# Graph network layer: neighbour sums, MLP, edge attention with segment softmax

A Trainium2 kernel in Tile, and a series of changes to it. Each change is traced through the code, then its result is given.

Edges lie as 1563 columns of 128, taken four columns a group: `g_rows` transposes the source ids on the TensorEngine, `g_same` compares them, `g_sum` adds equal-source rows by matmul, and `g_add` scatter-adds each column's results from the GpSimd queue into one of four DRAM tables. The four stages run one iteration apart, while the generators `side`, `norm` and `spread` slip weight setup, a destination histogram, one-hot matrices and edge windows between the groups. The tables are then read back, passed through two dense layers, and written as node rows to `ztab`. The first `N0` nodes get their attention softmax from a segmented scan over sorted edges, the others from one-hot matrices streamed back from `opd`, `ptd` and `hdd`. The tile framework derives all waits from the order in which the code touches tiles, and DMAs on the sync queue keep their written order through the group phase.

## The inputs

The reference program's inputs, by name, type and shape:

~~~text
x: float32 [12500, 64]
src: int32 [200000]
dst: int32 [200000]
edge_attr_2: float32 [200000, 2]
edge_attr_64: float32 [200000, 64]
L0_gnn_u: float32 [1, 64]
L0_gnn_W1: float32 [128, 128]
L0_gnn_b1: float32 [128]
L0_gnn_W2: float32 [128, 64]
L0_gnn_b2: float32 [64]
L1_gnn_W_fc: float32 [64, 64]
L1_gnn_W_attn: float32 [1, 386]
L1_gnn_W_edge: float32 [2, 2]
L1_gnn_W_e2n: float32 [64, 2]
L1_gnn_W_m1: float32 [64, 64]
L1_gnn_W_m2: float32 [64, 64]
~~~

## The kernel

This version passes the check below. Parts that the changes do not touch are left out, as marked.

~~~python
from contextlib import ExitStack
import numpy as np
import concourse.bass as bass
import concourse.tile as tile
from concourse import mybir
from concourse._compat import with_exitstack
from concourse.masks import make_identity
F32 = mybir.dt.float32
F16 = mybir.dt.float16
BF16 = mybir.dt.bfloat16
F8 = mybir.dt.float8e4
I32 = mybir.dt.int32
AF = mybir.ActivationFunctionType
ALU = mybir.AluOpType
AX = mybir.AxisListType
PSUM = bass.MemoryType.PSUM
DRAM = bass.MemoryType.DRAM
P = 128
N = 12500
E = 200000
D = 64
H = 98
NP = P * H
T = 1563
EP = P * T
NTAB = NP + P
KT = 4
G4 = 4
C0 = 4
NEG = -1.0e38
MAGIC = 12582912.0
EPS = 1e-5
WN = 5
WG = 16
SG = WN * WG
R = 96
GB = R // WG
WB = 4
NBLK = 7
H1 = -(-(N - NBLK * R * WN) // P)
H2 = H - H1
N0 = P * H1
WC = WN * H
C1 = 32
ECAP = E * N0 // N + 1250
TA = -(-ECAP // P)
EPA = P * TA
GR = 8
ELOW = (E * N0 // N - 1250) // GR * GR
NR = (E - ELOW) // GR + 1
PADW = P + GR
COST_H, COST_O, COST_D = 0.16, 0.65, 0.65
RATE = 2.3
W0 = 261
R1 = 68
DBG = 1
WSC = 1024.0
def bc(ap, shape):
    return ap.to_broadcast(list(shape))
@with_exitstack
def gnn_kernel(ctx, tc, x, src, dstx, ea2, ea64, W1, b1, W2, b2, WfcT, wattn, Wedge, We2nT, Wm1, Wm2, pw, out,
               dbg=None):
    nc = tc.nc
    V, S, PE, PL, SY = nc.vector, nc.scalar, nc.tensor, nc.gpsimd, nc.sync
    cp = ctx.enter_context(tc.tile_pool(name="const", bufs=1))
    dr = ctx.enter_context(tc.tile_pool(name="dram", bufs=1, space=DRAM))
    def nodes(t):
        return (t[:N0, :].rearrange("(p h) f -> p h f", p=P), t[N0:NP, :].rearrange("(p h) f -> p h f", p=P))
    def part(views, c0, c1):
        return views[0][:, c0:c1, :] if c1 <= H1 else views[1][:, c0 - H1 : c1 - H1, :]
    tabs = [dr.tile([NTAB, 65], F32, name=f"tab{k}") for k in range(KT)]
    ztab = dr.tile([NTAB, 66], F32, name="ztab")
    etab = dr.tile([NTAB, 1], F32, name="etab")
    dE = dr.tile([EP + NP, 1], F32, name="dE")
    states = dr.tile([EPA + P, R1], F32, name="states")
    srcw = dr.tile([NR, P], I32, name="srcw")
    ea2w = dr.tile([NR, 2 * P], F32, name="ea2w")
    recd = dr.tile([NBLK * R, 4 * P], F32, name="recd")
    opd = dr.tile([NBLK * R // WB, P, WB * P // 4], F32, name="opd")
    ptd = dr.tile([NBLK * R // WB, P, WB * P // 4], F32, name="ptd")
    hdd = dr.tile([NBLK * R // 2, P, 2 * WC // 4], F32, name="hdd")
    numt = dr.tile([NTAB, 65], F32, name="numt")
    attt = dr.tile([NTAB, 2], F32, name="attt")
    fst = dr.tile([NTAB, R1], F32, name="fst")
    tabv = [nodes(t) for t in tabs]
    zv, ev_ = nodes(ztab), nodes(etab)
    zs = cp.tile([P, H, 66], F32, name="zs")
    hT = cp.tile([P, NBLK, R], BF16, name="hT")
    cnt = cp.tile([P, H], F32, name="cnt")
    deg = cp.tile([P, H, 2], F32, name="deg")
    dsc = cp.tile([P, H1], I32, name="dsc")
    fin = cp.tile([P, H1], I32, name="fin")
    has = cp.tile([P, H1], F32, name="has")
    xn = cp.tile([P, H, D], F32, name="xn")
    NC0 = -(-T // W0)
    bad = cp.tile([P, NC0 + 1 + 2 * NBLK], F32, name="bad")
    badi = cp.tile([1, 1], I32, name="badi")
    V.memset(bad, 0.0)
    mid = ExitStack()
    mp = mid.enter_context(tc.tile_pool(name="mid", bufs=1))
    xbt = mp.tile([D, H, P], F32, name="xbt")
    l0 = ExitStack()
    l0.enter_context(tc.manual_schedule(engines={mybir.EngineType.SP}))
    lp = l0.enter_context(tc.tile_pool(name="l0", bufs=1))
    srci = lp.tile([P, T], I32, name="srci")
    sv0 = src[:EP].rearrange("(p t) -> p t", p=P)
    T0 = 64
    SY.dma_start(srci[:, :T0], sv0[:, :T0])
    pwt = cp.tile([P, 2], F32, name="pwt")
    SY.dma_start(pwt, pw)
    zero = zs.rearrange("p h f -> p (h f)")
    NZ = NTAB * 65 // P
    ZP = 20
    V.memset(zero[:, : NZ // ZP + 1], 0.0)
    def clear(k, c0, c1):
        tv = tabs[k].rearrange("(p h) f -> p (h f)", p=P)
        for c in range(c0, c1):
            a, b = NZ * c // ZP, NZ * (c + 1) // ZP
            SY.dma_start(tv[:, a:b], zero[:, : b - a])
    NX = 12
    xbufs = [lp.tile([P, C0, 66], F32, name=f"xb{i}") for i in range(NX)]
    ea = ea64.rearrange("p (t f) -> p t f", f=D)
    def load(c):
        if c * C0 < T:
            w = min(C0, T - c * C0)
            SY.dma_start(xbufs[c % NX][:, :w, :D], ea[:, c * C0 : c * C0 + w, :])
    load(0)
    clear(0, 0, ZP)
    load(1)
    clear(1, 0, ZP)
    load(2)
    load(3)
    clear(2, 0, ZP)
    load(4)
    load(5)
    load(6)
    clear(3, 0, ZP)
    for c in range(7, NX - 1):
        load(c)
    for c in range(T0, T, 375):
        SY.dma_start(srci[:, c : min(c + 375, T)], sv0[:, c : min(c + 375, T)])
    tab_of = [0] * 3 + [0, 1] * 2 + [0, 1, 2] * 2
    tab_of += [t % KT for t in range(T - len(tab_of))]
    ident = cp.tile([P, P], F32, name="ident")
    make_identity(nc, ident)
    tp = cp.tile([P, 1], F32, name="tp")
    PL.iota(tp, pattern=[[0, 1]], base=0, channel_multiplier=1, allow_small_or_imprecise_dtypes=True)
    io = cp.tile([P, P], F32, name="io")
    PL.iota(io, pattern=[[1, P]], base=0, channel_multiplier=0, allow_small_or_imprecise_dtypes=True)
    io490 = cp.tile([P, WC], F16, name="io490")
    PL.iota(io490, pattern=[[1, WC]], base=0, channel_multiplier=0, allow_small_or_imprecise_dtypes=True)
    for t in xbufs:
        V.memset(t[:, :, 64:65], 1.0)
        V.tensor_copy(t[:, :, 65:66], bc(pwt[:, None, 0:1], [P, C0, 1]))
    srcf = lp.tile([P, T], F32, name="srcf")
    V.tensor_copy(srcf[:, :T0], srci[:, :T0])
    trash = cp.tile([P, 1], F32, name="trash")
    V.tensor_scalar(trash, tp, float(NP), None, op0=ALU.add)
    iob = cp.tile([P, P], BF16, name="iob")
    V.tensor_copy(iob, io)
    idb = cp.tile([P, P], BF16, name="idb")
    V.tensor_copy(idb, ident)
    eps = cp.tile([P, 1], F32, name="eps")
    V.memset(eps, EPS)
    b2b = cp.tile([P, D], F32, name="b2b")
    w1s = cp.tile([P, P], F32, name="w1s")
    b1s = cp.tile([P, 1], F32, name="b1s")
    w2s = cp.tile([P, D], F32, name="w2s")
    wz = cp.tile([P, 67], F32, name="wz")
    vb = cp.tile([P, 2], F32, name="vb")
    mb = cp.tile([P, 2, D], F32, name="mb")
    mv = cp.tile([2, 2, D], F32, name="mv")
    w2c = cp.tile([P, D], F32, name="w2c")
    b2c = cp.tile([P, D], F32, name="b2c")
    def weights(wp_, ps0):
        SY.dma_start(b2b, bc(b2[None, :], [P, D]))
        SY.dma_start(w1s, W1)
        SY.dma_start(b1s, b1[:, None])
        SY.dma_start(w2s, W2)
        V.memset(wz, 0.0)
        V.memset(wz[D:, 66:67], 1.0 / D)
        SY.dma_start(wz[:D, :D], WfcT)
        blks = wp_.tile([D, 6], F32, name="blks")
        SY.dma_start(blks, wattn[0, : 6 * D].rearrange("(k f) -> f k", f=D))
        we = wp_.tile([2, 1], F32, name="we")
        SY.dma_start(we, wattn[0, 6 * D :][:, None])
        wed = wp_.tile([2, 2], F32, name="wed")
        SY.dma_start(wed, Wedge)
        we2 = wp_.tile([2, D], F32, name="we2")
        SY.dma_start(we2, We2nT)
        wm = wp_.tile([D, 2, D], F32, name="wm")
        SY.dma_start(wm[:, 0, :], Wm1)
        SY.dma_start(wm[:, 1, :], Wm2)
        yield 0.0
        yield 3.0
        red = wp_.tile([P, 2], F32, name="red")
        V.tensor_reduce(red[:, 0:1], w2s, axis=AX.X, op=ALU.add)
        V.tensor_scalar(red[:, 0:1], red[:, 0:1], 1.0 / D, None, op0=ALU.mult)
        V.tensor_scalar(w2c, w2s, red[:, 0:1], None, op0=ALU.subtract)
        V.tensor_reduce(red[:, 1:2], b2b, axis=AX.X, op=ALU.add)
        V.tensor_scalar(red[:, 1:2], red[:, 1:2], 1.0 / D, None, op0=ALU.mult)
        V.tensor_scalar(b2c, b2b, red[:, 1:2], None, op0=ALU.subtract)
        yield 1.0
        pt = ps0.tile([P, 512], F32, name="ptx")
        PE.transpose(pt[:D, :D], wz[:D, :D], ident[:D, :D])
        wfn = wp_.tile([D, D], F32, name="wfn")
        V.tensor_copy(wfn, pt[:D, :D])
        yield 3.0
        pq = ps0.tile([P, 512], F32, name="ptx")
        PE.matmul(pq[:D, 0:1], wfn, blks[:, 0:1], start=True, stop=True)
        PE.matmul(pq[:D, 1:2], wfn, blks[:, 3:4], start=True, stop=True)
        V.tensor_copy(wz[:D, D : D + 2], pq[:D, 0:2])
        yield 3.0
        pr = ps0.tile([P, 512], F32, name="ptx")
        PE.matmul(pr[:, 0:2], bc(we, [2, P]), wed, start=True, stop=True)
        PE.matmul(pr[:, 64:128], bc(wed[:, 0:1], [2, P]), we2, start=True, stop=True)
        PE.matmul(pr[:, 128:192], bc(wed[:, 1:2], [2, P]), we2, start=True, stop=True)
        V.tensor_copy(vb, pr[:, 0:2])
        V.tensor_copy(mb.rearrange("p a b -> p (a b)"), pr[:, 64:192])
        yield 3.0
        pw_ = ps0.tile([P, 512], F32, name="ptx")
        for k in range(2):
            PE.matmul(pw_[:2, k * D : (k + 1) * D], blks[:, k + 1 :: 3], wm[:, k, :], start=True, stop=True)
        V.tensor_copy(mv.rearrange("p a b -> p (a b)"), pw_[:2, : 2 * D])
        yield 3.0
    dpf = lp.tile([P, T], BF16, name="dpf")
    dhf = lp.tile([P, T], F32, name="dhf")
    wp = l0.enter_context(tc.tile_pool(name="l0w", bufs=3))
    wq = l0.enter_context(tc.tile_pool(name="win", bufs=1))
    psr = l0.enter_context(tc.tile_pool(name="psr", bufs=2, space=PSUM))
    psy = l0.enter_context(tc.tile_pool(name="psy", bufs=2, space=PSUM))
    psh = l0.enter_context(tc.tile_pool(name="psh", bufs=1, space=PSUM))
    psx = l0.enter_context(tc.tile_pool(name="psx", bufs=3, space=PSUM))
    def place(pp, hh, v, tmp):
        m, b = tmp
        V.tensor_scalar(m, v, float(N0), None, op0=ALU.is_ge)
        V.tensor_scalar(b, v, 1.0 / H2, (0.5 - N0) / H2 - 0.5, op0=ALU.mult, op1=ALU.add)
        V.tensor_scalar(b, b, MAGIC, MAGIC, op0=ALU.add, op1=ALU.subtract)
        V.tensor_scalar(hh, v, 1.0 / H1, 0.5 / H1 - 0.5, op0=ALU.mult, op1=ALU.add)
# ... lines 240 to 243 left out
        V.scalar_tensor_tensor(v, hh, -float(H1), v, op0=ALU.mult, op1=ALU.add)
        V.tensor_scalar(hh, hh, float(H1 - H2), float(H1 - N0), op0=ALU.mult, op1=ALU.add)
        V.tensor_tensor(hh, hh, m, op=ALU.mult)
        V.tensor_tensor(v, v, hh, op=ALU.add)
        V.scalar_tensor_tensor(v, b, -float(H2), v, op0=ALU.mult, op1=ALU.add)
    hist = psh.tile([P, 512], F32, name="hist")
    def side():
        yield from weights(wq, psx)
        for c in list(range(0, H1, 8)) + list(range(H1, H, 8)):
            e = min(c + 8, H1 if c < H1 else H)
            SY.dma_start(xn[:, c:e, :], part(nodes(x), c, e))
        for c in range(0, T, W0):
            w = min(W0, T - c)
            di = wq.tile([P, W0 + 1], I32, name="di0")
            a = dstx[c : c + 1]
            SY.dma_start(di[:, : w + 1], bass.AP(tensor=a.tensor, offset=a.offset, ap=[[T, P], [1, w + 1]]))
            vx = wq.tile([P, W0 + 1], F32, name="plx")
            v = vx[:, 1:]
            m, b, hh, pp = (wq.tile([P, W0], F32, name=f"pl{i}") for i in range(4))
            V.tensor_copy(vx[:, : w + 1], di[:, : w + 1])
# ... lines 264 to 266 left out
            V.tensor_copy(dpf[:, c : c + w], pp[:, :w])
            V.tensor_copy(dhf[:, c : c + w], v[:, :w])
            yield 5.0
        for t in range(T):
            op = wp.tile([P, P], BF16, name="op")
            V.tensor_scalar(op, iob, dpf[:, t : t + 1], None, op0=ALU.is_equal)
            oh = wp.tile([P, 2, H], BF16, name="oh")
            S.activation(oh[:, 0, :], iob[:, :H], AF.Abs, bias=dhf[:, t : t + 1], scale=-1.0)
            S.activation(oh[:, 1, :], oh[:, 0, :], AF.Relu, bias=1.0, scale=-1.0)
            PE.matmul(hist[:, :H], op, oh[:, 1, :], start=(t == 0), stop=(t == T - 1))
            yield COST_H
        V.tensor_copy(cnt, hist[:, :H])
        tot = wq.tile([P, 4], F32, name="tot")
        V.tensor_reduce(tot[:, 0:1], cnt[:, :H1], axis=AX.X, op=ALU.add)
        V.tensor_reduce(tot[:, 1:2], cnt[:, H1:], axis=AX.X, op=ALU.add)
        tri = wq.tile([P, 2, P], F32, name="tri")
# ... lines 283 to 285 left out
        pb = psx.tile([P, 512], F32, name="ptx")
# ... lines 287 to 290 left out
        ends = wq.tile([P, H], F32, name="ends")
        ones = wq.tile([P, H], F32, name="ones")
# ... lines 293 to 297 left out
        el = wq.tile([P, 1], F32, name="el")
        V.memset(el, float(E))
        S.dma_start(etab[NP:, :], el)
        f = wq.tile([P, H1], F32, name="f")
        V.tensor_scalar(f, ends[:, :H1], -1.0, 0.0, op0=ALU.add, op1=ALU.max)
        V.tensor_scalar(fin, f, float(EPA - 1), None, op0=ALU.min)
        none = wq.tile([P, H1], F32, name="none")
        PL.iota(none, pattern=[[1, H1]], base=EP, channel_multiplier=H1, allow_small_or_imprecise_dtypes=True)
# ... lines 306 to 313 left out
        for b in range(NBLK):
            n0 = N0 + b * R * WN
            en = wq.tile([R, 6], F32, name="en", bufs=2)
            S.dma_start(en[:, 0:1], etab[n0 - 1 : n0 - 1 + R * WN, :].rearrange("(r w) o -> r (w o)", w=WN)[:, 0:1])
            S.dma_start(en[:, 1:], etab[n0 : n0 + R * WN, :].rearrange("(r w) o -> r (w o)", w=WN))
            wr = wq.tile([R, 2], F32, name="wr", bufs=2)
# ... lines 320 to 326 left out
            ri = wq.tile([R, 1], I32, name="ri", bufs=2)
            V.tensor_scalar(ri, wr[:, 0:1], float(NR - 1), None, op0=ALU.min)
            sw = wq.tile([R, P], I32, name="sw")
            PL.indirect_dma_start(out=sw, out_offset=None, in_=srcw, in_offset=bass.IndirectOffsetOnAxis(ap=ri, axis=0))
            ew = wq.tile([R, 2 * P], F32, name="ew")
            PL.indirect_dma_start(out=ew, out_offset=None, in_=ea2w, in_offset=bass.IndirectOffsetOnAxis(ap=ri, axis=0))
            yield 1.0
            rec = wq.tile([R, 4, P], F32, name="rec")
# ... lines 335 to 344 left out
            pl = [wq.tile([R, P], F32, name=f"w{i}") for i in range(5)]
# ... lines 346 to 352 left out
            px = psx.tile([P, 512], F32, name="ptx")
            for i, a in enumerate((2, 0, 3)):
                PE.transpose(px[:, i * R : (i + 1) * R], pl[a], ident[:R, :R])
            pT = wq.tile([P, R], F32, name="pT", bufs=2)
            S.copy(pT, px[:, :R])
            S.copy(hT[:, b, :], px[:, R : 2 * R])
            cT = wq.tile([P, R], F32, name="cT", bufs=2)
            S.copy(cT, px[:, 2 * R : 3 * R])
            yield 4.0
            for i0 in range(0, R, WB):
                os = wq.tile([P, WB, P], F8, name="os", bufs=3)
                ps = wq.tile([P, WB, P], F8, name="ps", bufs=3)
                for i in range(WB):
                    V.tensor_scalar(os[:, i, :], iob, pT[:, i0 + i : i0 + i + 1], None, op0=ALU.is_equal, saturate=False)
                px = psx.tile([P, 512], F32, name="ptx")
                for i in range(WB):
                    PE.matmul(px[:, i * P : (i + 1) * P], os[:, i, :], idb, start=True, stop=True)
                S.copy(ps.rearrange("p a b -> p (a b)"), px[:, : WB * P], saturate=False)
                k = (b * R + i0) // WB
                S.dma_start(opd[k], os.rearrange("p a b -> p (a b)").bitcast(F32))
                S.dma_start(ptd[k], ps.rearrange("p a b -> p (a b)").bitcast(F32))
                yield COST_O
                for i in range(0, WB, 2):
                    hd = wq.tile([P, 2 * WC], F8, name="hd8", bufs=3)
                    for j in range(2):
                        V.tensor_scalar(hd[:, j * WC : (j + 1) * WC], io490, cT[:, i0 + i + j : i0 + i + j + 1], None,
                                        op0=ALU.is_equal, saturate=False)
                    S.dma_start(hdd[(b * R + i0 + i) // 2], hd.bitcast(F32))
                    yield COST_D
        bm = wq.tile([P, 2], F32, name="bm")
        V.tensor_reduce(bm[:, 0:1], bad, axis=AX.X, op=ALU.max)
        px = psx.tile([P, 512], F32, name="ptx")
# ... lines 385 to 387 left out
    LNW = 7
    def norm():
        for c0 in range(0, H, LNW):
            w = LNW
            xs = xn[:, c0 : c0 + w, :]
            mn = wp.tile([P, w], F32, name="ln_m", bufs=2)
            V.tensor_reduce(mn, xs, axis=AX.X, op=ALU.add)
            V.tensor_scalar(mn, mn, 1.0 / D, None, op0=ALU.mult)
            xc = wp.tile([P, w, D], F32, name="ln_c", bufs=2)
            V.tensor_tensor(xc, xs, bc(mn[:, :, None], [P, w, D]), op=ALU.subtract)
            sq = wp.tile([P, w, D], F32, name="ln_s", bufs=2)
            S.activation(sq, xc, AF.Square)
            yield 1.5
            vr = wp.tile([P, w], F32, name="ln_v", bufs=2)
# ... lines 402 to 408 left out
            for j in range(0, w, 4):
                k = min(4, w - j)
                pt = psx.tile([P, 512], F32, name="ptx")
                for i in range(k):
                    PE.transpose(pt[:D, i * P : (i + 1) * P], xc[:, j + i, :], ident)
                S.copy(xbt[:, c0 + j : c0 + j + k, :].rearrange("p h n -> p (h n)"), pt[:D, : k * P])
    def spread():
        z1 = wq.tile([P, 256], F32, name="z1")
        V.memset(z1, 0.0)
        SY.dma_start(ztab[NP:, :], z1[:, :66])
        SY.dma_start(states[EPA:, :], z1[:, :R1])
        left = NP - N0 - NBLK * R * WN
        if left > 0:
            SY.dma_start(numt[NP - left : NP, :], z1[:left, :65])
            SY.dma_start(attt[NP - left : NP, :], z1[:left, :2])
        dv = dE[:EPA, :].rearrange("(p t) o -> p (t o)", p=P)
        for c in range(0, TA, 256):
            w = min(256, TA - c)
            SY.dma_start(dv[:, c : c + w], z1[:, :w])
        yield
        step = 256
        for r in range(0, NR, step):
            n = min(step, NR - r)
            a = src[ELOW + GR * r : ELOW + GR * r + 1]
            SY.dma_start(srcw[r : r + n, :], bass.AP(tensor=a.tensor, offset=a.offset, ap=[[GR, n], [1, P]]))
# ... lines 434 to 436 left out
            yield
    groups = [(t, min(G4, T - t)) for t in range(0, T, G4)]
    NGR = len(groups)
    sides = side()
    norms = norm()
    spr = spread()
    kept = {}
    def g_rows(g):
        t0, w = groups[g]
        pr = psr.tile([P, G4, P], F32, name="pr")
        for i in range(w):
            PE.transpose(pr[:, i, :], bc(srcf[:, t0 + i : t0 + i + 1], [P, P]), ident)
        kept[g, "r"] = pr
    def g_same(g):
        t0, w = groups[g]
        pr = kept.pop((g, "r"))
        same = wp.tile([P, G4, P], F32, name="same")
        V.tensor_tensor(same[:, :w], pr[:, :w], bc(srcf[:, t0 : t0 + w, None], [P, w, P]), op=ALU.is_equal)
        kept[g, "s"] = same
    def g_sum(g):
        t0, w = groups[g]
        same = kept.pop((g, "s"))
        xb = xbufs[(t0 // C0) % NX]
        py = psy.tile([P, G4, 66], F32, name="py")
        for i in range(w):
            PE.matmul(py[:, i, :], same[:, i, :], xb[:, (t0 + i) % C0, :], start=True, stop=True)
        y = wp.tile([P, G4, 66], F32, name="y", bufs=5)
        S.copy(y[:, :w].rearrange("p a b -> p (a b)"), py[:, :w].rearrange("p a b -> p (a b)"))
        kept[g, "y"] = y
    def g_add(g):
        t0, w = groups[g]
        y = kept.pop((g, "y"))
        ix = wp.tile([P, G4], F32, name="ix", bufs=4)
        V.tensor_scalar(ix[:, :w], y[:, :w, 65], pwt[:, 1:2], None, op0=ALU.is_lt)
        V.scalar_tensor_tensor(ix[:, :w], srcf[:, t0 : t0 + w], trash, ix[:, :w], op0=ALU.subtract, op1=ALU.mult)
        ixi = wp.tile([P, G4], I32, name="ixi", bufs=5)
        V.tensor_scalar(ixi[:, :w], ix[:, :w], trash, None, op0=ALU.add)
        for i in range(w):
            PL.indirect_dma_start(
                out=tabs[tab_of[t0 + i]], out_offset=bass.IndirectOffsetOnAxis(ap=ixi[:, i : i + 1], axis=0),
                in_=y[:, i, :65], in_offset=None, compute_op=ALU.add)
    owed = 0.0
    done_side = done_norm = False
    for gi in range(NGR + 3):
        for lag, f in ((0, g_rows), (1, g_same), (2, g_sum), (3, g_add)):
            if 0 <= gi - lag < NGR:
                f(gi - lag)
        if gi + NX - 1 - 2 < NGR and gi >= 2:
            load(gi - 2 + NX - 1)
        if gi >= 10:
            next(spr, None)
        if 6 <= gi < 10:
            c = T0 + 375 * (gi - 6)
            V.tensor_copy(srcf[:, c : min(c + 375, T)], srci[:, c : min(c + 375, T)])
        if gi < 10:
            continue
        owed += RATE
        while owed > 0 and not (done_side and done_norm):
            if not done_norm and (gi % 12 == 11 or done_side) and gi > 24:
                for _ in range(2):
                    c = next(norms, None)
                    done_norm = c is None
                    owed -= c or 0.0
                if not done_side:
                    break
            elif not done_side:
                c = next(sides, None)
                done_side = c is None
                owed -= c or 0.0
            else:
                break
        if done_side:
            owed = 0.0
            print("side done", gi, NGR) if DBG and 0 else None
    for g in (sides, norms, spr):
# ... lines 512 to 515 left out
    tpool = m2.enter_context(tc.tile_pool(name="tabin", bufs=3))
    gp = m2.enter_context(tc.tile_pool(name="grp", bufs=3))
    psA = m2.enter_context(tc.tile_pool(name="psA", bufs=2, space=PSUM))
    psB = m2.enter_context(tc.tile_pool(name="psB", bufs=1, space=PSUM))
    psC = m2.enter_context(tc.tile_pool(name="psC", bufs=2, space=PSUM))
    psD = m2.enter_context(tc.tile_pool(name="psD", bufs=2, space=PSUM))
    psE = m2.enter_context(tc.tile_pool(name="psE", bufs=1, space=PSUM))
    scat = []
    ca = [(c, min(4, H1 - c)) for c in range(0, H1, 4)]
    cb = [(c, min(4, H - c)) for c in range(H1, H, 4)]
    cols = []
    while ca or cb:
        cols += ca[:2] + cb[:1]
        ca, cb = ca[2:], cb[1:]
    def st_load(g):
        c0, w = cols[g]
        parts = []
        for k in range(KT):
            tk = tpool.tile([P, 4, 65], F32, name=f"tk{k}")
            (SY if k % 2 == 0 else S).dma_start(tk[:, :w], part(tabv[k], c0, c0 + w))
            parts.append(tk)
        kept[g, "parts"] = parts
    def st_cat(g):
# ... lines 539 to 542 left out
        cat = gp.tile([P, 4, P], F32, name="cat")
# ... lines 544 to 546 left out
        pa = psA.tile([P, 512], F32, name="pa")
        for i in range(w):
            PE.transpose(pa[:, i * P : (i + 1) * P], cat[:, i, :], ident)
        h_ = gp.tile([P, 512], F32, name="h_")
        S.copy(h_[:, : w * P], pa[:, : w * P])
        kept[g, "h"] = h_
    def st_w1(g):
        c0, w = cols[g]
        n = w * P
        pb = psB.tile([P, 512], F32, name="pb")
        PE.matmul(pb[:, :n], w1s, kept.pop((g, "h"))[:, :n], start=True, stop=True)
        h1 = gp.tile([P, 512], F32, name="h1")
        S.activation(h1[:, :n], pb[:, :n], AF.Relu, bias=b1s)
        kept[g, "h1"] = h1
    def st_w2(g):
# ... lines 562 to 564 left out
        pc = psC.tile([P, 512], F32, name="pc")
        PE.matmul(pc[:D, :n], w2c, h1[:, :n], start=True, stop=True)
        px = psE.tile([P, 4, D], F32, name="px")
        for i in range(w):
            PE.matmul(px[:, i, :], h1[:, i * P : (i + 1) * P], w2s, start=True, stop=True)
        xc = gp.tile([D, 512], F32, name="xc")
        V.tensor_tensor(xc[:, :n], pc[:D, :n], xbt[:, c0 : c0 + w, :].rearrange("p h n -> p (h n)"), op=ALU.add)
        q = gp.tile([P, 512], F32, name="q")
        S.activation(q[:D, :n], xc[:, :n], AF.Relu)
        S.activation(q[D:, :n], xc[:, :n], AF.Square)
        V.tensor_tensor(xn[:, c0 : c0 + w, :], xn[:, c0 : c0 + w, :], bc(b2b[:, None, :], [P, w, D]), op=ALU.add)
        V.tensor_tensor(xn[:, c0 : c0 + w, :], xn[:, c0 : c0 + w, :], px[:, :w, :], op=ALU.add)
        kept[g, "q"] = q
    def st_z(g):
        c0, w = cols[g]
        q = kept.pop((g, "q"))
        pz = psD.tile([P, 4, P], F32, name="pz")
# ... lines 582 to 584 left out
        rs = gp.tile([P, 4], F32, name="rs")
# ... lines 586 to 596 left out
    NG = len(cols)
# ... lines 598 to 607 left out
    ep = ctx.enter_context(tc.tile_pool(name="edge", bufs=1))
    gt = ctx.enter_context(tc.tile_pool(name="gath", bufs=4))
    st = ctx.enter_context(tc.tile_pool(name="small", bufs=3))
    psf = ctx.enter_context(tc.tile_pool(name="psF", bufs=1, space=PSUM))
    src1 = src[:EPA].rearrange("(p t) -> p t", p=P)
    ea21 = ea2[: 2 * EPA].rearrange("(p t c) -> p t c", p=P, c=2)
    base = ep.tile([P, TA], F32, name="base")
    flag = ep.tile([P, TA], BF16, name="flag")
    sing = ep.tile([P, 4], F32, name="sing")
    fixi = ep.tile([P, 1], I32, name="fixi")
    kcol = ep.tile([P, 1], F32, name="kcol")
    carry = [ep.tile([P, R1], F32, name=f"carry{i}") for i in range(2)]
# ... lines 620 to 626 left out
    def fetch1(ci):
        if ci < len(chunks):
            t0, w = chunks[ci]
            si = gt.tile([P, C1], I32, name="si")
            SY.dma_start(si[:, :w], src1[:, t0 : t0 + w])
            e2 = gt.tile([P, C1, 2], F32, name="e2")
            SY.dma_start(e2[:, :w, :], ea21[:, t0 : t0 + w, :])
            ids[ci] = si, e2
    def gather(ci):
        if ci >= len(chunks):
            return
        t0, w = chunks[ci]
        g = gt.tile([P, C1 + 1, R1], F32, name="g")
        for i in range(w):
            PL.indirect_dma_start(
                out=g[:, i + 1, :66], out_offset=None, in_=ztab,
                in_offset=bass.IndirectOffsetOnAxis(ap=ids[ci][0][:, i : i + 1], axis=0))
        gs[ci] = g
# ... lines 645 to 647 left out
    ini = st.tile([P, 66], F32, name="ini", bufs=1)
    ine = st.tile([P, 1], F32, name="ine", bufs=1)
    d0 = st.tile([P, 1], I32, name="d0", bufs=1)
# ... lines 651 to 656 left out
    mq = mo.enter_context(tc.tile_pool(name="mom", bufs=1))
    mw = mo.enter_context(tc.tile_pool(name="momw", bufs=2))
    pm = mo.enter_context(tc.tile_pool(name="psM", bufs=1, space=PSUM))
    pmu = pm.tile([P, 512], F32, name="pmu")
    for h in range(H):
        PE.matmul(pmu[:2, :D], deg[:, h, :], zs[:, h, :D], start=(h == 0), stop=(h == H - 1))
    mu = mq.tile([2, D], F32, name="mu")
    S.activation(mu, pmu[:2, :D], AF.Copy, scale=1.0 / E)
    mub = mq.tile([P, D], F32, name="mub")
    pmb = pm.tile([P, 512], F32, name="pmb")
    PE.matmul(pmb[:, :D], bc(ident[:2, 1:2], [2, P]), mu, start=True, stop=True)
    V.tensor_copy(mub, pmb[:, :D])
    pk = pm.tile([P, 512], F32, name="pk")
    MB = 7
    for c0 in range(0, H, MB):
        sc = mw.tile([P, MB, 3, D], F32, name="sc")
# ... lines 673 to 679 left out
    ms = mq.tile([2, 3, D], F32, name="ms")
    S.activation(ms.rearrange("p a b -> p (a b)"), pk[:2, : 3 * D], AF.Copy, scale=1.0 / E)
    df_, mk = ms[:, 0, :], ms[:, 1:, :]
    dt = mq.tile([2, 2, D], F32, name="dt")
# ... lines 684 to 689 left out
    sg = mq.tile([2, 2, D], F32, name="sg")
# ... lines 691 to 698 left out
    ks = mq.tile([2, 1], F32, name="ks")
    V.tensor_reduce(ks, mk.rearrange("p a b -> p (a b)"), axis=AX.X, op=ALU.add)
    on1 = mq.tile([2, P], F32, name="on1")
# ... lines 702 to 704 left out
    s3 = ep.tile([P, 3, H], BF16, name="s3")
    sr = mq.tile([P, 2, H], F32, name="sr")
# ... lines 707 to 713 left out
    eq = mq.tile([P, TA], F32, name="eq")
    df = mq.tile([P, TA], F32, name="df")
    di = mq.tile([P, TA], I32, name="di")
    dpi = mq.tile([P, TA], I32, name="dpi")
# ... lines 718 to 727 left out
    lim = mq.tile([P, 4], F32, name="lim")
# ... lines 729 to 738 left out
    ap_ = win.enter_context(tc.tile_pool(name="amat", bufs=2))
    aw = win.enter_context(tc.tile_pool(name="aw", bufs=3))
    ar_ = win.enter_context(tc.tile_pool(name="arow", bufs=1))
    psg = win.enter_context(tc.tile_pool(name="psg", bufs=2, space=PSUM))
    psw = win.enter_context(tc.tile_pool(name="psw", bufs=3, space=PSUM))
    pso = win.enter_context(tc.tile_pool(name="pso", bufs=1, space=PSUM))
    pst = win.enter_context(tc.tile_pool(name="pst", bufs=1, space=PSUM))
    wts = {}
    def logits(b):
        sT = ar_.tile([P, R], F32, name="sT", bufs=2)
        junk = ar_.tile([P, H], BF16, name="junk")
        pend = []
        def select():
            i, g, j = pend.pop(0)
            V.scalar_tensor_tensor(junk, iob[:, :H], hT[:, b, i : i + 1], g[:, j * H : (j + 1) * H],
                                   op0=ALU.is_equal, op1=ALU.mult, accum_out=sT[:, i : i + 1])
        pts = {}
        def fetch(k):
            if k < R // WB:
                pts[k] = aw.tile([P, WB, P], F8, name="pts", bufs=4)
                SY.dma_start(pts[k].rearrange("p a b -> p (a b)").bitcast(F32), ptd[b * R // WB + k])
# ... lines 760 to 762 left out
        for i in range(R):
            j = i % WB
            if j == 0:
                fetch(i // WB + 2)
                g = psg.tile([P, 512], F32, name="pg")
            for k in range(3):
                PE.matmul(g[:, j * H : (j + 1) * H], pts[i // WB][:, j, :], s3[:, k, :], start=(k == 0), stop=(k == 2))
            pend.append((i, g, j))
            if len(pend) > 3:
# ... lines 772 to 776 left out
    def softmax(b):
        n0 = N0 + b * R * WN
        sT = wts.pop((b, "s"))
        rec = ar_.tile([R, 4, P], F32, name="rec1")
        SY.dma_start(rec.rearrange("r a e -> r (a e)"), recd[b * R : (b + 1) * R, :])
        d5 = ar_.tile([R, 2, WN], F32, name="d5", bufs=2)
        SY.dma_start(d5[:, 0, :], ztab[n0 : n0 + R * WN, 65:66].rearrange("(r w) o -> r (w o)", w=WN))
        V.tensor_scalar(d5[:, 0, :], d5[:, 0, :], kcol[:R], None, op0=ALU.add)
        ps = pst.tile([P, 512], F32, name="pst_")
        PE.transpose(ps[:R, :P], sT, ident)
        a = ar_.tile([R, P], F32, name="arow_a")
        V.tensor_tensor(a, ps[:R, :P], rec[:, 1, :], op=ALU.add)
        mk = ar_.tile([R, WN, P], F32, name="mk5")
        for w in range(WN):
            V.tensor_scalar(mk[:, w, :], rec[:, 0, :], float(w), None, op0=ALU.is_equal)
        tm = ar_.tile([R, WN, P], F32, name="tm5")
        t1 = ar_.tile([R, P], F32, name="arow_t")
# ... lines 794 to 802 left out
        V.tensor_tensor(a, a, t1, op=ALU.subtract)
        V.tensor_scalar(a, a, 0.0, None, op0=ALU.min)
        S.activation(a, a, AF.Exp)
        PE.transpose(ps[:, P : P + R], a, ident[:R, :R])
        w16 = ar_.tile([P, 2, R], F16, name="w16")
        wf = ar_.tile([P, 2, R], F32, name="wf", bufs=2)
        V.tensor_scalar(wf[:, 1, :], ps[:, P : P + R], WSC, None, op0=ALU.mult)
        V.tensor_copy(w16[:, 0, :], wf[:, 1, :])
        V.tensor_copy(wf[:, 0, :], w16[:, 0, :])
# ... lines 812 to 814 left out
        at = ar_.tile([R, WN, 2], F32, name="at", bufs=2)
# ... lines 816 to 820 left out
    def sums(b):
        wf = wts[b, "w"]
        ops = {}
        def fetch(k):
            if k < R // WB:
                ops[k] = aw.tile([P, WB, P], F8, name="ops", bufs=4)
                SY.dma_start(ops[k].rearrange("p a b -> p (a b)").bitcast(F32), opd[b * R // WB + k])
        hds = {}
        def fetchh(k):
            if k < R // 2:
                hds[k] = aw.tile([P, 2 * WC], F8, name="hds", bufs=5)
                SY.dma_start(hds[k].bitcast(F32), hdd[b * R // 2 + k])
# ... lines 833 to 835 left out
        fetchh(1)
        prep, pend = {}, []
        def product(i):
            W, hd = prep.pop(i)
            pw3 = psw.tile([P, 512], F32, name="pw3")
            for k in range(2):
                PE.matmul(pw3[:, :WC], W[:, k, :], hd, start=(k == 0), stop=(k == 1))
            pend.append((i, pw3))
        def evac():
            i, pw3 = pend.pop(0)
            q = i % WG
            if q == 0:
                wts["A"] = ap_.tile([P, H, SG], F32, name="A")
            A = wts["A"]
            S.copy(A[:, :, q * WN : (q + 1) * WN], pw3[:, :WC].rearrange("p (h w) -> p h w", w=WN))
            if q < WG - 1:
                return
            gg = (b * R + i) // WG
            po = pso.tile([P, 512], F32, name="po")
            def prod(h):
                PE.matmul(po[:SG, :65], A[:, h, :], zs[:, h, :65], start=(h == 0), stop=(h == H - 1))
            def outp():
                o = aw.tile([SG, 65], F32, name="onum")
                S.activation(o, po[:SG, :65], AF.Copy, scale=1.0 / WSC)
                SY.dma_start(numt[N0 + gg * SG : N0 + (gg + 1) * SG, :], o)
            for h in range(H):
                late.append(lambda h=h: prod(h))
            late.append(outp)
        for i in range(R + 4):
            if i < R:
                if i % WB == 0:
                    fetch(i // WB + 2)
                W = aw.tile([P, 2, P], F16, name="W", bufs=4)
                for k in range(2):
                    S.activation(W[:, k, :], ops[i // WB][:, i % WB, :], AF.Copy, scale=wf[:, k, i : i + 1])
                if i % 2 == 0:
                    fetchh(i // 2 + 2)
                prep[i] = W, hds[i // 2][:, i % 2 * WC : (i % 2 + 1) * WC]
# ... lines 874 to 882 left out
    def windows():
# ... lines 884 to 886 left out
        yield
        for b in range(NBLK):
            a = sums(b)
            c = logits(b + 1) if b + 1 < NBLK else iter(())
            for _ in a:
                next(c, None)
                yield
            for _ in c:
                pass
            if b + 1 < NBLK:
                softmax(b + 1)
                yield
        while late:
            late.pop(0)()
    NU = R + 1 + NBLK * R + NBLK - 1
# ... lines 902 to 908 left out
    def advance(frac):
        nonlocal made
        while made < NU * frac:
            if next(units, 0) == 0:
                break
            made += 1
    for ci, (t0, w) in enumerate(chunks):
# ... lines 916 to 921 left out
        u = st.tile([P, C1], F32, name="u")
# ... lines 923 to 925 left out
        att = st.tile([P, C1], F32, name="att")
        V.scalar_tensor_tensor(att[:, :w], u[:, :w], 0.01, u[:, :w], op0=ALU.mult, op1=ALU.max)
        M = st.tile([P, C1 + 1], F32, name="M")
        if mprev is None:
            V.memset(M[:, 0:1], NEG)
        else:
            V.tensor_copy(M[:, 0:1], mprev)
        V.tensor_tensor_scan(M[:, 1 : w + 1], flag[:, sl], att[:, :w], M[:, 0:1], op0=ALU.add, op1=ALU.max)
        mprev = M[:, w : w + 1]
        ar = st.tile([P, 2, C1 + 1], F32, name="ar")
# ... lines 936 to 939 left out
        ex = st.tile([P, 2, C1 + 1], F32, name="ex")
# ... lines 941 to 959 left out
    fp = ctx.enter_context(tc.tile_pool(name="fix", bufs=1))
    K = 67
    pf = psf.tile([P, 512], F32, name="pf")
    pt = pf[:, : 3 * P].rearrange("p (a b) -> p a b", a=3)
    fl = fp.tile([P, 1], F32, name="fl")
# ... lines 965 to 968 left out
    tr = fp.tile([K, 3, P], F32, name="tr")
    V.tensor_copy(tr.rearrange("p a b -> p (a b)"), pt[:K, :3, :].rearrange("p a b -> p (a b)"))
    mu_ = fp.tile([K, P + 1], F32, name="mu_")
    V.memset(mu_[:, 0:1], NEG)
    V.tensor_tensor_scan(mu_[:, 1:], tr[:, 2, :], tr[:, 1, :], NEG, op0=ALU.add, op1=ALU.max)
    fx = fp.tile([K, 2, P], F32, name="fx")
# ... lines 975 to 979 left out
    up = fp.tile([K, P + 1], F32, name="up")
# ... lines 981 to 985 left out
    rowf = fp.tile([P, R1], F32, name="rowf")
    PL.indirect_dma_start(out=rowf, out_offset=None, in_=states,
                          in_offset=bass.IndirectOffsetOnAxis(ap=fixi, axis=0))
    cf = fp.tile([P, 8], F32, name="cf")
# ... lines 990 to 999 left out
    op_ = ctx.enter_context(tc.tile_pool(name="outp", bufs=2))
    ov = (out[:N0, :].rearrange("(p h) f -> p h f", p=P), out[N0:NP, :].rearrange("(p h) f -> p h f", p=P))
    nv, av = nodes(numt), nodes(attt)
    def finish(c0, w, num, at, den):
        o = op_.tile([P, 7, D], F32, name="o")
        o2 = op_.tile([P, 7, D], F32, name="o2")
        V.tensor_tensor(o[:, :w], bc(at[:, :, 0:1], [P, w, D]), bc(mb[:, 0:1, :], [P, w, D]), op=ALU.mult)
        V.tensor_tensor(o2[:, :w], bc(at[:, :, 1:2], [P, w, D]), bc(mb[:, 1:2, :], [P, w, D]), op=ALU.mult)
        V.tensor_tensor(o[:, :w], o[:, :w], num, op=ALU.add)
        V.tensor_tensor(o[:, :w], o[:, :w], o2[:, :w], op=ALU.add)
        V.tensor_tensor(o[:, :w], o[:, :w], bc(den[:, :, None], [P, w, D]), op=ALU.mult)
        V.tensor_tensor(o[:, :w], o[:, :w], xn[:, c0 : c0 + w, :], op=ALU.add)
        SY.dma_start(part(ov, c0, c0 + w), o[:, :w])
    for c0 in range(H1, H, 7):
        w = min(7, H - c0)
        r = op_.tile([P, 7, 65], F32, name="rw")
        SY.dma_start(r[:, :w], part(nv, c0, c0 + w))
        a = op_.tile([P, 7, 2], F32, name="ra")
        SY.dma_start(a[:, :w], part(av, c0, c0 + w))
        rc = op_.tile([P, 7], F32, name="rcw")
# ... lines 1020 to 1022 left out
    for c0 in range(0, H1, 7):
        w = min(7, H1 - c0)
        r = op_.tile([P, 7, R1], F32, name="r")
# ... lines 1026 to 1028 left out
        rc = op_.tile([P, 7], F32, name="rc")
# ... lines 1030 to 1032 left out
    with tc.If(nc.values_load(badi[0:1, 0:1], min_val=0, max_val=1)):
        with tc.tile_pool(name="any", bufs=2) as qp, tc.tile_pool(name="psAny", bufs=1, space=PSUM) as qs:
            z0 = qp.tile([P, 11, R1], F32, name="z0", bufs=1)
# ... lines 1036 to 1039 left out
            with tc.For_i(0, T, 1) as t:
                si = qp.tile([P, 2], I32, name="qsi")
                SY.dma_start(si[:, 0:1], sv0[:, bass.ds(t, 1)])
                SY.dma_start(si[:, 1:2], dstx[1:].rearrange("(p t) -> p t", p=P)[:, bass.ds(t, 1)])
                e2 = qp.tile([P, 1, 2], F32, name="qe2")
                SY.dma_start(e2, ea2[: 2 * EP].rearrange("(p t c) -> p t c", p=P, c=2)[:, bass.ds(t, 1), :])
                zr = qp.tile([P, 66], F32, name="qzr")
                PL.indirect_dma_start(out=zr, out_offset=None, in_=ztab,
                                      in_offset=bass.IndirectOffsetOnAxis(ap=si[:, 0:1], axis=0))
                zd = qp.tile([P, 66], F32, name="qzd")
                PL.indirect_dma_start(out=zd, out_offset=None, in_=ztab,
                                      in_offset=bass.IndirectOffsetOnAxis(ap=si[:, 1:2], axis=0))
                old = qp.tile([P, R1], F32, name="qold")
                PL.indirect_dma_start(out=old, out_offset=None, in_=fst,
                                      in_offset=bass.IndirectOffsetOnAxis(ap=si[:, 1:2], axis=0))
                a = qp.tile([P, 6], F32, name="qa")
# ... lines 1056 to 1061 left out
                pq = qs.tile([P, 512], F32, name="pq")
                PE.transpose(pq[:, :P], bc(a[:, 5:6], [P, P]), ident)
                PE.transpose(pq[:, P : 2 * P], bc(a[:, 0:1], [P, P]), ident)
                same = qp.tile([P, 2, P], F32, name="qsame")
# ... lines 1066 to 1069 left out
                new = qp.tile([P, R1], F32, name="qnew")
# ... lines 1071 to 1074 left out
                y = qp.tile([P, R1], F32, name="qy")
# ... lines 1076 to 1078 left out
                ps = qs.tile([P, 512], F32, name="pqs")
# ... lines 1080 to 1084 left out
            for c0 in list(range(0, H1, 7)) + list(range(H1, H, 7)):
                w = min(7, (H1 if c0 < H1 else H) - c0)
                r = qp.tile([P, 7, R1], F32, name="qr")
                SY.dma_start(r[:, :w], part(fv, c0, c0 + w))
                rc = qp.tile([P, 7], F32, name="qrc")
# ... lines 1090 to 1092 left out
_INS = ["x", "src", "dstx", "ea2", "ea64", "W1", "b1", "W2", "b2", "WfcT", "wattn", "Wedge", "We2nT", "Wm1", "Wm2", "pw"]
OUT = (NP, D)
# ... lines 1095 to 1112 left out
def kernel(**inputs):
# ... lines 1114 to 1118 left out
    for name in _INS:
        arrays[f"in_{name}"] = a[name]
        args.append(nc.dram_tensor(f"in_{name}", a[name].shape, mybir.dt.from_np(a[name].dtype), kind="ExternalInput").ap())
    args.append(nc.dram_tensor("out_0", OUT, F32, kind="ExternalOutput").ap())
# ... lines 1123 to 1127 left out
~~~

## The check

Each version is built for the chip and then run in the instruction-level simulator with its race detector on. The run must end, and the outputs must be finite and agree with the reference within bounds. A version can fail by a data race (a PSUM bank conflict among them), a semaphore race, a deadlock, NaN or inf, wrong values, a read of memory that it has not written, or a refusal by the build. The simulator fills memory that was never written with NaN and refuses most reads of bytes that still belong to an earlier tile. Tile gives a tile its slot at its first write; tiles of one tag take their slots in the order in which the code first writes them, while other ready work may be reordered; a deadlock over slots is found when the kernel is built.

## Change 1, to the kernel above

~~~diff
--- before.py
+++ after.py
@@ -76,9 +76,9 @@
     srcw = dr.tile([NR, P], I32, name="srcw")
     ea2w = dr.tile([NR, 2 * P], F32, name="ea2w")
     recd = dr.tile([NBLK * R, 4 * P], F32, name="recd")
-    opd = dr.tile([NBLK * R // WB, P, WB * P // 4], F32, name="opd")
-    ptd = dr.tile([NBLK * R // WB, P, WB * P // 4], F32, name="ptd")
-    hdd = dr.tile([NBLK * R // 2, P, 2 * WC // 4], F32, name="hdd")
+    opd = dr.tile([NBLK * R // WB, P, WB * P], F8, name="opd")
+    ptd = dr.tile([NBLK * R // WB, P, WB * P], F8, name="ptd")
+    hdd = dr.tile([NBLK * R // 2, P, 2 * WC], F8, name="hdd")
     numt = dr.tile([NTAB, 65], F32, name="numt")
     attt = dr.tile([NTAB, 2], F32, name="attt")
     fst = dr.tile([NTAB, R1], F32, name="fst")
@@ -260,6 +260,8 @@
             vx = wq.tile([P, W0 + 1], F32, name="plx")
             v = vx[:, 1:]
             m, b, hh, pp = (wq.tile([P, W0], F32, name=f"pl{i}") for i in range(4))
+            if c == 0:
+                V.tensor_copy(srcf[:, T0:], srci[:, T0:])
             V.tensor_copy(vx[:, : w + 1], di[:, : w + 1])
             V.scalar_tensor_tensor(m[:, :w], vx[:, :w], 0.0, v[:, :w], op0=ALU.add, op1=ALU.is_gt,
                                    accum_out=bad[:, c // W0 : c // W0 + 1])
@@ -369,15 +371,15 @@
                     PE.matmul(px[:, i * P : (i + 1) * P], os[:, i, :], idb, start=True, stop=True)
                 S.copy(ps.rearrange("p a b -> p (a b)"), px[:, : WB * P], saturate=False)
                 k = (b * R + i0) // WB
-                S.dma_start(opd[k], os.rearrange("p a b -> p (a b)").bitcast(F32))
-                S.dma_start(ptd[k], ps.rearrange("p a b -> p (a b)").bitcast(F32))
+                S.dma_start(opd[k], os.rearrange("p a b -> p (a b)"))
+                S.dma_start(ptd[k], ps.rearrange("p a b -> p (a b)"))
                 yield COST_O
                 for i in range(0, WB, 2):
-                    hd = wq.tile([P, 2 * WC], F8, name="hd8", bufs=3)
+                    hd = wq.tile([P, 2, WC], F8, name="hd8", bufs=3)
                     for j in range(2):
-                        V.tensor_scalar(hd[:, j * WC : (j + 1) * WC], io490, cT[:, i0 + i + j : i0 + i + j + 1], None,
+                        V.tensor_scalar(hd[:, j, :], io490, cT[:, i0 + i + j : i0 + i + j + 1], None,
                                         op0=ALU.is_equal, saturate=False)
-                    S.dma_start(hdd[(b * R + i0 + i) // 2], hd.bitcast(F32))
+                    S.dma_start(hdd[(b * R + i0 + i) // 2], hd.rearrange("p a b -> p (a b)"))
                     yield COST_D
         bm = wq.tile([P, 2], F32, name="bm")
         V.tensor_reduce(bm[:, 0:1], bad, axis=AX.X, op=ALU.max)
@@ -485,9 +487,6 @@
             load(gi - 2 + NX - 1)
         if gi >= 10:
             next(spr, None)
-        if 6 <= gi < 10:
-            c = T0 + 375 * (gi - 6)
-            V.tensor_copy(srcf[:, c : min(c + 375, T)], srci[:, c : min(c + 375, T)])
         if gi < 10:
             continue
         owed += RATE
@@ -507,7 +506,7 @@
                 break
         if done_side:
             owed = 0.0
-            print("side done", gi, NGR) if DBG and 0 else None
+            print("side done", gi, NGR) if DBG else None
     for g in (sides, norms, spr):
         for _ in g:
             pass
@@ -756,7 +755,7 @@
         def fetch(k):
             if k < R // WB:
                 pts[k] = aw.tile([P, WB, P], F8, name="pts", bufs=4)
-                SY.dma_start(pts[k].rearrange("p a b -> p (a b)").bitcast(F32), ptd[b * R // WB + k])
+                SY.dma_start(pts[k].rearrange("p a b -> p (a b)"), ptd[b * R // WB + k])
         fetch(0)
         fetch(1)
         g = None
@@ -824,12 +823,12 @@
         def fetch(k):
             if k < R // WB:
                 ops[k] = aw.tile([P, WB, P], F8, name="ops", bufs=4)
-                SY.dma_start(ops[k].rearrange("p a b -> p (a b)").bitcast(F32), opd[b * R // WB + k])
+                SY.dma_start(ops[k].rearrange("p a b -> p (a b)"), opd[b * R // WB + k])
         hds = {}
         def fetchh(k):
             if k < R // 2:
-                hds[k] = aw.tile([P, 2 * WC], F8, name="hds", bufs=5)
-                SY.dma_start(hds[k].bitcast(F32), hdd[b * R // 2 + k])
+                hds[k] = aw.tile([P, 2, WC], F8, name="hds", bufs=5)
+                SY.dma_start(hds[k].rearrange("p a b -> p (a b)"), hdd[b * R // 2 + k])
         fetch(0)
         fetch(1)
         fetchh(0)
@@ -870,7 +869,7 @@
                     S.activation(W[:, k, :], ops[i // WB][:, i % WB, :], AF.Copy, scale=wf[:, k, i : i + 1])
                 if i % 2 == 0:
                     fetchh(i // 2 + 2)
-                prep[i] = W, hds[i // 2][:, i % 2 * WC : (i % 2 + 1) * WC]
+                prep[i] = W, hds[i // 2][:, i % 2, :]
             for _ in range(-(-H // (WG - 3))):
                 if late:
                     late.pop(0)()
~~~

The change stores opd, ptd and hdd as F8 instead of bitcast F32, moves the conversion of srcf[:, T0:] from the group loop into the first dstx chunk of side(), and enables a debug print. Two things are to be checked: whether the F8 DRAM tiles and reshaped hd and hds tiles keep every element in place, and whether srcf[:, T0:] is written before the first g_rows that reads it.

`opd` and `ptd` held `WB * P // 4` = 128 floats a row, 512 bytes, and now hold 512 one-byte elements; `hdd` goes from 245 floats to 980 bytes. With `hd` as `[P, 2, WC]`, element (j, c) sits at j * 490 + c, which is where `hd[:, j * WC : (j + 1) * WC]` had it, and `hds[i // 2][:, i % 2, :]` reads the same 490 bytes. Every element keeps its place.

`g_rows(16)` has t0 = 64 and transposes `srcf` columns 64 to 67 at the top of iteration gi = 16. `V.tensor_copy(srcf[:, :T0], srci[:, :T0])` ends at column 63. The new copy stands behind the seven yields of `weights`, worth 0 + 3 + 1 + 3 + 3 + 3 + 3 = 16. `sides` advances only from gi = 10, while `owed > 0`: six iterations of `RATE` give 13.8 and seven give 16.1, so the eighth `next(sides, None)`, which issues the copy, falls in iteration 16, below the stage loop.

The framework therefore orders the copy after that read. All four slices of `pr` are transposes of columns not yet written, hence NaN throughout.

Verdict: it produces NaN or inf.

Result: the version produced NaN or inf.

~~~text
NonfiniteError: pr_785 has 65536 nan elements, 100%
~~~

## Change 2, to the kernel above

~~~diff
--- before.py
+++ after.py
@@ -76,9 +76,9 @@
     srcw = dr.tile([NR, P], I32, name="srcw")
     ea2w = dr.tile([NR, 2 * P], F32, name="ea2w")
     recd = dr.tile([NBLK * R, 4 * P], F32, name="recd")
-    opd = dr.tile([NBLK * R // WB, P, WB * P // 4], F32, name="opd")
-    ptd = dr.tile([NBLK * R // WB, P, WB * P // 4], F32, name="ptd")
-    hdd = dr.tile([NBLK * R // 2, P, 2 * WC // 4], F32, name="hdd")
+    opd = dr.tile([NBLK * R // WB, P, WB * P], F8, name="opd")
+    ptd = dr.tile([NBLK * R // WB, P, WB * P], F8, name="ptd")
+    hdd = dr.tile([NBLK * R // 2, P, 2 * WC], F8, name="hdd")
     numt = dr.tile([NTAB, 65], F32, name="numt")
     attt = dr.tile([NTAB, 2], F32, name="attt")
     fst = dr.tile([NTAB, R1], F32, name="fst")
@@ -260,6 +260,8 @@
             vx = wq.tile([P, W0 + 1], F32, name="plx")
             v = vx[:, 1:]
             m, b, hh, pp = (wq.tile([P, W0], F32, name=f"pl{i}") for i in range(4))
+            if c == 0:
+                V.tensor_copy(srcf[:, T0:], srci[:, T0:])
             V.tensor_copy(vx[:, : w + 1], di[:, : w + 1])
             V.scalar_tensor_tensor(m[:, :w], vx[:, :w], 0.0, v[:, :w], op0=ALU.add, op1=ALU.is_gt,
                                    accum_out=bad[:, c // W0 : c // W0 + 1])
@@ -369,15 +371,15 @@
                     PE.matmul(px[:, i * P : (i + 1) * P], os[:, i, :], idb, start=True, stop=True)
                 S.copy(ps.rearrange("p a b -> p (a b)"), px[:, : WB * P], saturate=False)
                 k = (b * R + i0) // WB
-                S.dma_start(opd[k], os.rearrange("p a b -> p (a b)").bitcast(F32))
-                S.dma_start(ptd[k], ps.rearrange("p a b -> p (a b)").bitcast(F32))
+                S.dma_start(opd[k], os.rearrange("p a b -> p (a b)"))
+                S.dma_start(ptd[k], ps.rearrange("p a b -> p (a b)"))
                 yield COST_O
                 for i in range(0, WB, 2):
-                    hd = wq.tile([P, 2 * WC], F8, name="hd8", bufs=3)
+                    hd = wq.tile([P, 2, WC], F8, name="hd8", bufs=3)
                     for j in range(2):
-                        V.tensor_scalar(hd[:, j * WC : (j + 1) * WC], io490, cT[:, i0 + i + j : i0 + i + j + 1], None,
+                        V.tensor_scalar(hd[:, j, :], io490, cT[:, i0 + i + j : i0 + i + j + 1], None,
                                         op0=ALU.is_equal, saturate=False)
-                    S.dma_start(hdd[(b * R + i0 + i) // 2], hd.bitcast(F32))
+                    S.dma_start(hdd[(b * R + i0 + i) // 2], hd.rearrange("p a b -> p (a b)"))
                     yield COST_D
         bm = wq.tile([P, 2], F32, name="bm")
         V.tensor_reduce(bm[:, 0:1], bad, axis=AX.X, op=ALU.max)
@@ -507,7 +509,7 @@
                 break
         if done_side:
             owed = 0.0
-            print("side done", gi, NGR) if DBG and 0 else None
+            print("side done", gi, NGR) if DBG else None
     for g in (sides, norms, spr):
         for _ in g:
             pass
@@ -756,7 +758,7 @@
         def fetch(k):
             if k < R // WB:
                 pts[k] = aw.tile([P, WB, P], F8, name="pts", bufs=4)
-                SY.dma_start(pts[k].rearrange("p a b -> p (a b)").bitcast(F32), ptd[b * R // WB + k])
+                SY.dma_start(pts[k].rearrange("p a b -> p (a b)"), ptd[b * R // WB + k])
         fetch(0)
         fetch(1)
         g = None
@@ -824,12 +826,12 @@
         def fetch(k):
             if k < R // WB:
                 ops[k] = aw.tile([P, WB, P], F8, name="ops", bufs=4)
-                SY.dma_start(ops[k].rearrange("p a b -> p (a b)").bitcast(F32), opd[b * R // WB + k])
+                SY.dma_start(ops[k].rearrange("p a b -> p (a b)"), opd[b * R // WB + k])
         hds = {}
         def fetchh(k):
             if k < R // 2:
-                hds[k] = aw.tile([P, 2 * WC], F8, name="hds", bufs=5)
-                SY.dma_start(hds[k].bitcast(F32), hdd[b * R // 2 + k])
+                hds[k] = aw.tile([P, 2, WC], F8, name="hds", bufs=5)
+                SY.dma_start(hds[k].rearrange("p a b -> p (a b)"), hdd[b * R // 2 + k])
         fetch(0)
         fetch(1)
         fetchh(0)
@@ -870,7 +872,7 @@
                     S.activation(W[:, k, :], ops[i // WB][:, i % WB, :], AF.Copy, scale=wf[:, k, i : i + 1])
                 if i % 2 == 0:
                     fetchh(i // 2 + 2)
-                prep[i] = W, hds[i // 2][:, i % 2 * WC : (i % 2 + 1) * WC]
+                prep[i] = W, hds[i // 2][:, i % 2, :]
             for _ in range(-(-H // (WG - 3))):
                 if late:
                     late.pop(0)()
~~~

The change stores opd, ptd and hdd as F8 instead of bitcast F32, adds to side() a conversion of srcf[:, T0:] beside the one in the group loop, and enables a debug print. Two things are to be checked: whether the added write leaves every reader of srcf with the right values, and whether the F8 tiles, with hd and hds reshaped, return the bytes stored.

Iterations 6 to 9 still copy `srci` into `srcf` from columns 64, 439, 814 and 1189, the last piece ending at 1563. The first reader past column 63 is `g_rows(16)`, in iteration 16, so its columns 64 to 67 are written by then. The added `V.tensor_copy(srcf[:, T0:], srci[:, T0:])` follows the yields of `weights`, worth 16; `RATE` times seven is 16.1, so it is issued in iteration 16, after `g_rows(16)`. It converts the same integers with the same instruction. The framework makes it wait for the earlier read and makes `g_same(16)`, in iteration 17, wait for it. Readers before and after it see equal floats.

A row of `opd` or `ptd` was 128 floats and is now 512 one-byte elements; a row of `hdd` was 245 floats and is now 980. Source and destination of each DMA share the dtype, so bytes move without a cast. `hd[:, j, :]` covers offsets j * 490 to j * 490 + 489, and `hds[i // 2][:, i % 2, :]` reads that half back. The `bufs` counts stay 3, 5, 4 and 4.

Verdict: it passes the check.

Result: the version passed the check.

## Change 3, to the kernel above

~~~diff
--- before.py
+++ after.py
@@ -426,7 +426,7 @@
             w = min(256, TA - c)
             SY.dma_start(dv[:, c : c + w], z1[:, :w])
         yield
-        step = 256
+        step = 512
         for r in range(0, NR, step):
             n = min(step, NR - r)
             a = src[ELOW + GR * r : ELOW + GR * r + 1]
@@ -485,12 +485,9 @@
             load(gi - 2 + NX - 1)
         if gi >= 10:
             next(spr, None)
-        if 6 <= gi < 10:
-            c = T0 + 375 * (gi - 6)
-            V.tensor_copy(srcf[:, c : min(c + 375, T)], srci[:, c : min(c + 375, T)])
-        if gi < 10:
+        if gi < 3:
             continue
-        owed += RATE
+        owed += 2.9
         while owed > 0 and not (done_side and done_norm):
             if not done_norm and (gi % 12 == 11 or done_side) and gi > 24:
                 for _ in range(2):
~~~

The change doubles step in spread() to 512, removes the gi 6 to 9 copies from srci to srcf, starts the side work at group 3, and raises its rate to 2.9. Two things are to be checked: whether the 512-row pieces still fill every row of srcw and ea2w, and whether every column of srcf is written before g_rows, g_same and g_add read it.

`ELOW` is 146200, so `NR` is 53800 // 8 + 1 = 6726. With `step = 512` the loop makes thirteen pieces of 512 rows and one of 70, and `srcw[r : r + n, :]` covers rows 0 to 6725. Row r still begins at `ELOW + GR * r` with a row step of `GR`, so a larger piece moves the same words. The generator is also drained after the group loop. For `srcw` this piece size breaks nothing.

`V.tensor_copy(srcf[:, :T0], srci[:, :T0])` fills columns 0 to 63. The block under `if 6 <= gi < 10:` carried the other 1499 columns, 64 to 1562, from `srci` into `srcf`, and the diff deletes it. The DMA still fills `srci`, but the readers take `srcf`.

Groups 0 to 15 use columns 0 to 63 and are served. In iteration 16 `g_rows(16)` has t0 = 64 and hands `srcf[:, 64:65]` to `PE.transpose`, a column of `srcf` that nothing has filled. `g_same(16)` and `g_add(16)` would next read columns 64 to 67 for the comparison and the scatter indices. On a chip these would be leftover bytes, giving wrong rows.

Verdict: it reads memory that it has not written, or goes out of bounds.

Result: the version read memory that it had not written, or went out of bounds.

~~~text
RuntimeError: Attempt to read data for sbuf tensor srcf_244 (id: 35) accessed memory that's uninitialized
~~~
